# A change to a kernel

A Trainium2 kernel in raw Bass. Each change is traced through the code before it is run; then its result is given, and at the end why.

## The inputs

From the reference program:

~~~python
kernel_name = 'mk_adaln_ffn_d1_seqx_r2_b56b73'
~~~

The reference program's inputs, by name, type and shape:

~~~text
x: float32 [16, 512, 512]
fside_Bx1x1024x16_0: float32 [16, 1, 512, 16]
cond_1024: float32 [16, 512]
L0_cond_W: float32 [512, 512]
L0_cond_fc_bias: float32 [512]
L0_ffn_w_router: float32 [512, 16]
L0_ffn_b_router: float32 [16]
L0_ffn_w1: float32 [2048, 512]
L0_ffn_b1: float32 [2048]
L0_ffn_w2: float32 [512, 2048]
L0_ffn_b2: float32 [512]
~~~

## The kernel

This version passes the check below. Parts that the changes do not touch are left out, as marked.

~~~python
from contextlib import ExitStack
import concourse.bass as bass
from concourse import mybir
P = 128
NB = 16
NTOK = 512
D = 512
NE = 16
KC = D // P
TOPK = 4
ROWS = NB * NTOK
TILE = 512
FULL = (ROWS * TOPK - NE * (TILE - 1) + TILE - 1) // TILE
HALF = TILE // 2
HALVES = (ROWS * TOPK - FULL * TILE + NE * (HALF - 1)) // HALF
NTILE = FULL + (HALVES + 1) // 2
SLOTS = 4 * NB
# ... lines 18 to 24 stand in the diff
NSUM = ROWS // SUM
ZP = 6 * RANK
# ... lines 27 to 32 stand in the diff
AX = mybir.AxisListType
F32 = mybir.dt.float32
F32R = mybir.dt.float32r
BF16 = mybir.dt.bfloat16
I32 = mybir.dt.int32
LOWRANK_SCALE = 1.0 / (512 * 16)
HI, LO = 0, 1
def unlocked_by(j):
    return (j + 19) // 4 - 1 if j < FULL else NB
def chunks(j):
# ... lines 43 to 48 stand in the diff
        if 1 <= s <= SLOTS:
            batch[s - 1] = n
            n += 1
        if 0 <= s - LAG + 1 < NTILE:
            for c in range(chunks(s - LAG + 1)):
                tile[s - LAG + 1, c] = n
# ... lines 55 to 57 left out
def rows_in(j):
    return sum(16 * (experts(i) + 1) for i in range(j % 2, j + 1, 2))
def per_half(j):
    return sum(experts(i) for i in range(j + 1))
def adaln_ffn(nc, xT, xrow, fvT, fuT, cond, fc, wT, wrT, br, w1T, b1T, w2T, b2R, outT):
    with ExitStack() as ctx:
        def sb(name, shape, dt):
            return ctx.enter_context(nc.sbuf_tensor(name, shape, dt))
        def sem(name):
            return ctx.enter_context(nc.semaphore(name))
        xg = nc.dram_tensor("xg", (LREG * NE, W), F32, kind="Internal").ap()
        yt = nc.dram_tensor("yt", (ROWS * TOPK, D), F32, kind="Internal").ap()
        table = nc.dram_tensor("table", (P, 8), I32, kind="Internal").ap()
        gbd = nc.dram_tensor("gbd", (NB, D), F32, kind="Internal").ap()
        w1f = sb("w1f", [P, NE, D], F32)
        w2f = sb("w2f", [P, NE, D], F32)
        w1c = sb("w1c", [P, 2, D], F32R)
        w2c = sb("w2c", [P, 2, D], F32R)
        w2l = sb("w2l", [P, NE, D], F32R)
        xs = sb("xs", [P, 2, KC, 2, NTOK], F32R)
        stx = sb("stx", [P, 4, D], F32)
        grow = sb("grow", [P, 2, 4, W], F32)
        gsb = sb("gsb", [P, KC, 2, TILE], F32R)
        gr = sb("gr", [P, 2, 4, W], F32)
        ys = sb("ys", [P, 2, 4, D], F32)
        hv = sb("hv", [P, TILE], F32)
        hh = sb("hh", [P, TILE], F32R)
        hl = sb("hl", [P, TILE], F32R)
        fu = sb("fu", [ZB, D], F32)
# ... lines 87 to 90 left out
        base = sb("base", [P, NE], BF16)
        tokid = sb("tokid", [P, SLOTS], I32)
# ... lines 93 to 100 left out
        top = sb("top", [P, 4, 8], F32)
        rep = sb("rep", [P, 4, NE + 4], F32)
        keep = sb("keep", [P, 4, NE], BF16)
# ... lines 104 to 110 stand in the diff
        tpair = sb("tpair", [NE, 2], BF16)
        tpos = sb("tpos", [NE, 1], I32)
        tval = sb("tval", [NE, 2, 4], I32)
        thalf = sb("thalf", [NE, 2], I32)
        hoff = sb("hoff", [NE, 2], F32)
        tzero = sb("tzero", [P, 2, 4], I32)
        tabi = sb("tabi", [P, 2, 2, 4], I32)
        order = sb("order", [P, 2], I32)
        above = sb("above", [P, 4, TOPK - 1], F32)
# ... lines 120 to 122 left out
        ids = sb("ids", [P, 6, 4], I32)
        lay = [ctx.enter_context(nc.psum_tensor(f"lay{c}", [P, 512], F32)) for c in range(2)]
        trn = [ctx.enter_context(nc.psum_tensor(f"trn{c}", [P, 512], F32)) for c in range(2)]
        hid = ctx.enter_context(nc.psum_tensor("hid", [P, 512], F32))
        rps = ctx.enter_context(nc.psum_tensor("rps", [P, 512], F32))
        yps = [ctx.enter_context(nc.psum_tensor(f"yps{c}", [P, 512], F32)) for c in range(2)]
        lgs = rep[:, :, 0:NE]
        over, slot, stop8 = lexp, lsub, top
        wrf = ys[:, 1, 0, 0:KC * NE].rearrange("p (k e) -> p k e", k=KC)
        fcr = ys[0:NE, 0, 0, :]
        gb = ys[0:NE, 0, 1, :]
        wst = gr[:, 0, :, 0:D]
        spare, ebase, cnt, fold, fnew, isnew, tover, tdif, twice, tsec, tnum, tskip = (
# ... lines 136 to 139 left out
        uw = w2l[0:ZB, 12, :]
        zs = w2l[0:ZB, 13, :]
        vw = w2l[:, 14, 0:KC * 6 * RANK].rearrange("p (k a h r) -> p k a h r", k=KC, a=3, h=2)
# ... lines 143 to 149 stand in the diff
        xin = ([grow[:, n, 2 * m:2 * m + 2, 0:D] for n in range(2) for m in range(2)]
               + [w2f[:, 2 * m:2 * m + 2, :] for m in range(8)]
               + [w1f[:, 2 * m:2 * m + 2, :] for m in range(8)])
        early = 12
        gri = gr[:, :, :, :].bitcast(I32)
        s_w = [sem(f"s_w_{k}") for k in range(KC)]
# ... lines 156 to 163 stand in the diff
        s_last = [sem(f"s_last_{n}") for n in range(2)]
        s_gr = [sem(f"s_gr_{n}") for n in range(2)]
        g_z, g_id, g_up, g_tok, g_k = (sem(n) for n in ("g_z", "g_id", "g_up", "g_tok", "g_k"))
        p_z, p_w, p_r, p_lt, p_rk, p_cnt, p_pos, p_tn, p_f1, p_y = (
            sem(n) for n in ("p_z", "p_w", "p_r", "p_lt", "p_rk", "p_cnt", "p_pos", "p_tn", "p_f1", "p_y"))
        a_wh, a_xh, a_v, a_u, a_z, a_gel, a_exp, a_wr, a_tn, a_hv, a_hh, a_w1, a_w2, a_p2, a_one, a_y = (
            sem(n) for n in ("a_wh", "a_xh", "a_v", "a_u", "a_z", "a_gel", "a_exp", "a_wr", "a_tn", "a_hv", "a_hh",
                             "a_w1", "a_w2", "a_p2", "a_one", "a_y"))
        v_c, v_gb, v_wl, v_xl, v_v, v_u, v_z, v_wr, v_tn, v_id, v_lg, v_k, v_sub, v_keep, v_ms = (
            sem(n) for n in ("v_c", "v_gb", "v_wl", "v_xl", "v_v", "v_u", "v_z", "v_wr", "v_tn", "v_id", "v_lg",
                             "v_k", "v_sub", "v_keep", "v_ms"))
        v_sv, v_macc, v_ix, v_ta, v_tb, v_hl, v_w1, v_w2, v_p2, v_y, v_one, v_cnt, v_sum = (
            sem(n) for n in ("v_sv", "v_macc", "v_ix", "v_ta", "v_tb", "v_hl", "v_w1", "v_w2", "v_p2", "v_y", "v_one", "v_cnt", "v_sum"))
        block = ctx.enter_context(nc.Block())
        @block.sync
        def _(sp):
            def load_x(s):
                if s >= 4:
                    sp.wait_ge(v_xl, s - 3)
                sp.dma_start(stx[:, s % 4, :], xT[s]).then_inc(s_x[s % 4], 16)
# ... lines 184 to 187 left out
            def load_u(b):
# ... lines 189 to 193 left out
                sp.dma_start(fu[ZP:ZB, :], gbd[b:b + 1, :].broadcast_to([2, D])).then_inc(s_fu, 16)
# ... lines 195 to 204 left out
            sp.wait_ge(v_c, 1)
# ... lines 206 to 212 left out
            def load_tile(j):
                b = unlocked_by(j)
                if j >= FULL:
                    sp.wait_ge(s_tb, 16 * (NB + 2))
                    b = NB - 1
                else:
                    sp.wait_ge(s_tb, 16 * (b + 1))
                n, size = (experts(j), HALF) if j >= FULL else (1, TILE)
                at = []
# ... lines 222 to 230 stand in the diff
                    sp.wait_ge(v_wl, KC)
                else:
                    sp.wait_ge(p_tn, TURN_TILE[j - 2, 3] + 1)
                    sp.wait_ge(v_id, j - 1)
                    sp.wait_ge(v_w1, per_half(j - 2))
                for h in range(n):
                    sp.dma_start(gr[:, j % 2, size // P * h:size // P * (h + 1), :], xg[bass.DynSlice(at[h], size), :].rearrange(
# ... lines 238 to 240 left out
            def load_sum(i):
# ... lines 242 to 244 left out
                sp.dma_start(xin[i % n], xrow[i * SUM:(i + 1) * SUM, :].rearrange(
                    "(p h) d -> p h d", p=P)).then_inc(s_xr[i % n], 16)
            def load_parts(i):
                sp.dma_start(yin[i % len(yin)], yt[i * SUM * TOPK:(i + 1) * SUM * TOPK, :].rearrange(
                    "(p r) d -> p r d", p=P)).then_inc(s_yin[i % len(yin)], 16)
            for s in range(LAG + NTILE):
                b, q = divmod(s, 4)
                j = s - LAG
                if s + 8 < SLOTS:
                    load_x(s + 8)
                if q == 2 and b + 1 < NB:
                    load_u(b + 1)
                if q == 2 and b + 2 < NB:
                    load_v(b + 2)
                if 2 <= s < 2 + NE:
                    sp.dma_start(w1f[:, s - 2, :], w1T[s - 2]).then_inc(s_ws, 16)
# ... lines 261 to 268 stand in the diff
                if s == SLOTS + 16:
                    sp.wait_ge(p_tn, TURN_BATCH[SLOTS - 1] + 1)
                    sp.wait_ge(v_ix, NB)
                    sp.wait_ge(v_p2, NE)
                    sp.wait_ge(v_w2, PRE)
                if SLOTS + 16 <= s < SLOTS + 16 + early:
                    load_sum(s - SLOTS - 16)
            sp.wait_ge(v_w1, per_half(NTILE - 1))
            for i in range(early, len(xin)):
                load_sum(i)
# ... lines 279 to 286 stand in the diff
                                 "(p r) d -> p r d", p=P)[:, 4 * h:4 * h + 4, :]).then_inc(s_last[h], 16)
            for i in range(len(yin)):
                load_parts(i)
            for i in range(NSUM - 1):
# ... lines 291 to 293 left out
                elif i + len(yin) == NSUM - 1:
                    for h in range(2):
                        load_last(h)
                sp.dma_start(outT[i * SUM:(i + 1) * SUM, :].rearrange("(p h) d -> p h d", p=P),
                             ys[:, i // 2 % 2, i % 2 * 2:i % 2 * 2 + 2, :]).then_inc(s_out[i % 4], 16)
# ... lines 299 to 301 left out
            for h in range(2):
                sp.wait_ge(v_sum, 2 * i + 2 * h + 2)
                sp.dma_start(outT[i * SUM:(i + 1) * SUM, :].rearrange("(p h) d -> p h d", p=P)[:, h, :],
                             ys[:, i // 2 % 2, i % 2 * 2 + h, :]).then_inc(s_last[h], 16)
# ... lines 306 to 310 left out
        def _(pool):
            pool.memset(idf[:, :], 0.0).then_inc(g_z, 1)
            pool.memset(upper[:, :], 0.0).then_inc(g_z, 1)
            pool.memset(base[:, :], 0.0).then_inc(g_z, 1)
            pool.memset(tzero[:, :, 0:2], 0).then_inc(g_z, 1)
            pool.memset(tzero[:, :, 2:4], HALF).then_inc(g_z, 1)
            pool.wait_ge(g_z, 5)
            pool.affine_select(out=idf[:, :], in_=idf[:, :], compare_op=ALU.not_equal, fill=1.0, base=0,
# ... lines 319 to 332 stand in the diff
            pool.iota(twice[:, :], [[0, 1]], base=2 * 96, channel_multiplier=2,
                      allow_small_or_imprecise_dtypes=True).then_inc(g_k, 1)
            pool.iota(hoff[:, :], [[HALF, 2]], base=0, channel_multiplier=0,
                      allow_small_or_imprecise_dtypes=True).then_inc(g_k, 1)
            pool.iota(lim[:, :], [[LREG, NE]], base=LREG, channel_multiplier=0,
                      allow_small_or_imprecise_dtypes=True).then_inc(g_k, 1)
            pool.iota(order[:, :], [[1, 2]], base=0, channel_multiplier=2).then_inc(g_k, 1)
            def place_rows(b, q):
                pool.wait_ge(v_ix, b + 1)
                j = 4 * (b - RING + 3) - 1
                if j >= 0:
                    pool.wait_ge(s_gr[j % 2], 32 * (j // 2 + 1))
# ... lines 345 to 352 stand in the diff
                    pool.wait_ge(s_t0, 16)
                else:
                    pool.wait_ge(s_tb, 16 * n)
                if n < NB:
                    pool.indirect_dma_start(out=table, out_offset=bass.IndirectOffsetOnAxis(ap=tpos[:, 0:1], axis=0),
                                            in_=tval[:, :, :].rearrange("e h f -> e (h f)"),
                                            in_offset=None).then_inc(s_tb, 16)
                    return
                for h in range(2):
                    pool.indirect_dma_start(out=table.rearrange("r (h f) -> (r h) f", h=2),
                                            out_offset=bass.IndirectOffsetOnAxis(ap=thalf[:, h:h + 1], axis=0),
                                            in_=tval[:, h, :], in_offset=None).then_inc(s_tb, 16)
            def send(j, c):
                if c % 2 == 0:
                    pool.wait_ge(a_y, 2 * j + c // 2 + 1)
                else:
# ... lines 369 to 387 stand in the diff
            r = [act.alloc_register(f"r_act{n}") for n in range(6)]
            def split_w(k):
                act.wait_ge(s_w[k], 16)
                act.activation(wls[:, k, HI, :], wst[:, k, :], ACT.Copy).then_inc(a_wh, 1)
            def split_x(s):
# ... lines 393 to 396 left out
                act.activation(xs[:, b % 2, :, HI, q * P:(q + 1) * P],
                               stx[:, q, :].rearrange("p (k t) -> p k t", k=KC), ACT.Copy).then_inc(a_xh, 1)
            def split_v(b):
# ... lines 400 to 402 left out
                act.activation(vw[:, :, :, HI, :], fv[:, :, :].unsqueeze(2).broadcast_to([P, KC, 3, RANK]),
                               ACT.Copy).then_inc(a_v, 1)
            def split_u(b):
# ... lines 406 to 408 left out
                act.activation(uw[:, :], fu[:, :], ACT.Copy).then_inc(a_u, 1)
            def split_z(b):
                act.wait_ge(p_z, b + 1)
                if b > 0:
                    act.wait_ge(p_w, 4 * b)
# ... lines 414 to 423 stand in the diff
                if s >= 2:
                    act.wait_ge(p_r, s // 2)
                act.activation(gsa[:, :, HI, h * P:(h + 1) * P],
                               trn[n % 2][:, :].rearrange("p (k t) -> p k t", k=KC), ACT.Copy).then_inc(a_tn, 1)
            def take_tile(j, c):
# ... lines 429 to 432 left out
                act.activation(gsb[:, :, HI, c * P:(c + 1) * P],
                               trn[n % 2][:, :].rearrange("p (k t) -> p k t", k=KC), ACT.Copy).then_inc(a_tn, 1)
            def split_w1(j, h):
# ... lines 436 to 444 left out
                act.activation(w1x[h][:, HI, :], w1f[:, bass.DynSlice(e, 1), :].rearrange("p a d -> p (a d)"),
                               ACT.Copy).then_inc(a_w1, 1)
                return e
            def presplit_w2(e):
                act.wait_ge(p_w, SLOTS)
                act.activation(w2h[:, e, :], w2f[:, e, :], ACT.Copy).then_inc(a_p2, 1)
            def hidden(j, e):
# ... lines 452 to 454 left out
                n = TILE if j < FULL else HALF
                for h in range(len(e)):
                    act.activation(hv[:, h * n:(h + 1) * n], hid[:, h * n:(h + 1) * n], ACT.Relu,
                                   bias=b1c[:, bass.DynSlice(e[h], 1)]).then_inc(a_hv, 1)
            def split_hidden(j):
# ... lines 460 to 462 left out
                n = chunks(j) * P
                act.activation(hh[:, 0:n], hv[:, 0:n], ACT.Copy).then_inc(a_hh, 1)
            def split_w2(j, e):
                if j > 0:
                    act.wait_ge(p_y, 4 * j)
                act.activation(w2c[:, HI, :], w2f[:, bass.DynSlice(e, 1), :].rearrange("p a d -> p (a d)"),
                               ACT.Copy).then_inc(a_w2, 1)
# ... lines 470 to 478 stand in the diff
            for s in range(4):
                split_x(s)
# ... lines 481 to 484 left out
            act.activation(zs[ZP:ZB, :], hv[ZP:ZB, :], ACT.Copy).then_inc(a_one, 1)
            expert = {}
            for s in range(LAG + NTILE + 1):
                b, q = divmod(s, 4)
                j = s - LAG
                if q == 0 and b < NB:
                    split_z(b)
                if s + 4 < SLOTS:
                    split_x(s + 4)
                if q == 1 and b + 1 < NB:
# ... lines 495 to 497 left out
                if q == 2 and 1 <= b <= NB:
                    act.wait_ge(v_sub, b)
                    act.activation(lexp[:, :, :], lsub[:, :, :], ACT.Exp).then_inc(a_exp, 1)
                if s < SLOTS:
                    gelu(s)
                if s == 1:
                    act.wait_ge(s_br, 48)
                    act.activation(wrs[:, :, 0:NE], wrf, ACT.Copy).then_inc(a_wr, 1)
# ... lines 506 to 526 left out
        def _(dve):
            chain = [0]
            def step(ins):
                chain[0] += 1
                ins.then_inc(v_k, 1)
                dve.wait_ge(v_k, chain[0])
# ... lines 533 to 542 left out
            def split_x(s):
                b, q = divmod(s, 4)
                cols = slice(q * P, (q + 1) * P)
                dve.wait_ge(a_xh, s + 1)
                dve.tensor_tensor(xs[:, b % 2, :, LO, cols], stx[:, q, :].rearrange("p (k t) -> p k t", k=KC),
                                  xs[:, b % 2, :, HI, cols].bitcast(F32), ALU.subtract).then_inc(v_xl, 1)
# ... lines 549 to 560 left out
            def take_batch(s):
                n, h = TURN_BATCH[s], s % 2
                dve.wait_ge(a_tn, n + 1)
                dve.tensor_tensor(gsa[:, :, LO, h * P:(h + 1) * P],
                                  trn[n % 2][:, :].rearrange("p (k t) -> p k t", k=KC),
                                  gsa[:, :, HI, h * P:(h + 1) * P].bitcast(F32), ALU.subtract).then_inc(v_tn, 1)
            def take_tile(j, c):
                n = TURN_TILE[j, c]
                dve.wait_ge(a_tn, n + 1)
                dve.tensor_tensor(gsb[:, :, LO, c * P:(c + 1) * P],
                                  trn[n % 2][:, :].rearrange("p (k t) -> p k t", k=KC),
                                  gsb[:, :, HI, c * P:(c + 1) * P].bitcast(F32), ALU.subtract).then_inc(v_tn, 1)
# ... lines 573 to 579 stand in the diff
                                       last, ALU.is_gt))
                step(dve.tensor_reduce(kth[:, :], above[:, :, :], AX.X, ALU.add))
                if j < FULL:
                    dve.tensor_tensor(ids[:, j % 6, :], kth[:, :], gri[:, j % 2, :, D], ALU.add).then_inc(v_id, 1)
                    return
                chain[0] += 1
                dve.tensor_tensor(idd[:, :], kth[:, :], gri[:, j % 2, :, D], ALU.add).then_inc(v_k, 1)
# ... lines 587 to 589 left out
                dve.scalar_tensor_tensor(ids[:, j % 6, :], skip[:, :], float(TOPK * ROWS), idd[:, :],
                                         ALU.mult, ALU.max).then_inc(v_id, 1)
            def logits(b):
# ... lines 593 to 595 left out
                dve.tensor_scalar(lgT[:, :], rps[0:2 * NE, :], brc[:, 0:1], None, ALU.add).then_inc(v_lg, 1)
            def choose(b):
                halves = rps[:, 256:384].rearrange("p (q h e) -> p q e h", q=4, h=2)
                dve.wait_ge(p_lt, b + 1)
                step(dve.tensor_reduce(lgs, halves, AX.X, ALU.add))
# ... lines 601 to 603 left out
            def choose_rest(b):
                dve.wait_ge(a_exp, b + 1)
                step(dve.tensor_reduce(lsum[:, :], lexp[:, :, :], AX.X, ALU.add))
# ... lines 607 to 610 left out
                step(dve.memset(top[:, :, TOPK:8], -1.0))
# ... lines 612 to 616 left out
                dve.tensor_reduce(msum[:, :], keep[:, :, :].rearrange("p q e -> p e q"), AX.X,
                                  ALU.add).then_inc(v_ms, 1)
            def place(b):
# ... lines 620 to 624 left out
                dve.scalar_tensor_tensor(slot[:, :, :], over[:, :, :], -float(LRING), at,
                                         ALU.mult, ALU.add).then_inc(v_sv, 1)
                dve.wait_ge(v_sv, b + 1)
                step(dve.tensor_tensor(slot[:, :, :], slot[:, :, :], keep[:, :, :], ALU.mult))
                dve.wait_ge(v_ms, b + 1)
                dve.tensor_tensor(macc[:, :], macc[:, :], msum[:, :], ALU.add).then_inc(v_macc, 1)
# ... lines 631 to 642 stand in the diff
                dve.wait_ge(v_cnt, b + 1)
                step(dve.tensor_scalar(cmp[:, :], thr[:, :], cnt[:, 0:1], None, ALU.is_le))
                step(dve.tensor_reduce(fnew[:, :], cmp[:, :], AX.X, ALU.add))
                step(dve.tensor_tensor(isnew[:, :], fnew[:, :], fold[:, :], ALU.subtract))
                step(dve.tensor_copy(tpair[:, 0:1], fold[:, :]))
                dve.tensor_copy(tpair[:, 1:2], isnew[:, :]).then_inc(v_ta, 1)
            def partial_tiles():
                step(dve.scalar_tensor_tensor(cnt[:, :], fold[:, :], -float(TILE), cnt[:, :], ALU.mult, ALU.add))
                step(dve.tensor_scalar(isnew[:, :], cnt[:, :], 0.5, None, ALU.is_gt))
                step(dve.tensor_scalar(tsec[:, :], cnt[:, :], HALF + 0.5, None, ALU.is_gt))
                step(dve.tensor_tensor(tnum[:, :], isnew[:, :], tsec[:, :], ALU.add))
                step(dve.tensor_scalar(tpair[:, 0:1], fold[:, :], 2.0, None, ALU.mult))
                dve.tensor_copy(tpair[:, 1:2], tnum[:, :]).then_inc(v_ta, 1)
            def list_ends(n):
# ... lines 657 to 660 left out
                step(dve.tensor_scalar(tover[:, :], fold[:, :], RING - 0.5, -float(LRING), ALU.is_gt, ALU.mult))
                step(dve.scalar_tensor_tensor(tover[:, :], fold[:, :], float(TILE), tover[:, :], ALU.mult, ALU.add))
                step(dve.tensor_tensor(tover[:, :], tover[:, :], ebase[:, :], ALU.add))
            def tile_rows(n):
                dve.wait_ge(p_pos, n + 1)
                list_ends(n)
                step(dve.tensor_tensor(tdif[:, :], rps[0:NE, 452:453], spare[:, :], ALU.subtract))
                step(dve.scalar_tensor_tensor(tpos[:, :], tdif[:, :], isnew[:, 0:1], spare[:, :], ALU.mult, ALU.add))
                step(dve.tensor_tensor(tval[:, :, 1], tover[:, 0:1].broadcast_to([NE, 2]), hoff[:, :], ALU.add))
                step(dve.tensor_scalar(tval[:, :, 3], tover[:, 0:1].broadcast_to([NE, 2]), float(TILE - 1), None, ALU.add))
                dve.tensor_copy(fold[:, :], fnew[:, :]).then_inc(v_tb, 1)
                dve.wait_ge(v_tb, n + 1)
            def half_rows():
                dve.wait_ge(p_pos, NB + 1)
# ... lines 675 to 682 left out
                step(dve.tensor_tensor(tover[:, :], tover[:, :], cnt[:, :], ALU.add))
                step(dve.tensor_copy(tval[:, 0, 1:2], tskip[:, :]))
                step(dve.tensor_scalar(tval[:, 0, 3:4], tskip[:, :], float(HALF - 1), None, ALU.add))
                step(dve.tensor_scalar(tval[:, 1, 1:2], tover[:, :], -float(HALF), None, ALU.add))
                dve.tensor_scalar(tval[:, 1, 3:4], tover[:, :], -1.0, None, ALU.add).then_inc(v_tb, 1)
            def split_w1(j, h):
# ... lines 689 to 694 left out
                dve.tensor_tensor(w1x[h][:, LO, :], w1f[:, bass.DynSlice(e, 1), :].rearrange("p a d -> p (a d)"),
                                  w1x[h][:, HI, :].bitcast(F32), ALU.subtract).then_inc(v_w1, 1)
                return e
            def presplit_w2(e):
                dve.wait_ge(p_r, SLOTS // 2)
                dve.wait_ge(a_p2, e + 1)
                dve.tensor_tensor(w2l[:, e, :], w2f[:, e, :], w2h[:, e, :].bitcast(F32), ALU.subtract).then_inc(v_p2, 1)
            def split_w2(j, e):
                dve.wait_ge(a_w2, j + 1)
                dve.tensor_tensor(w2c[:, LO, :], w2f[:, bass.DynSlice(e, 1), :].rearrange("p a d -> p (a d)"),
                                  w2c[:, HI, :].bitcast(F32), ALU.subtract).then_inc(v_w2, 1)
            def hidden(j):
                dve.wait_ge(a_hh, j + 1)
                n = chunks(j) * P
# ... lines 709 to 717 stand in the diff
                chain[0] += 1
                dve.tensor_tensor(x, x, b2f[:, :].unsqueeze(1).broadcast_to([P, 2, D]), ALU.add).then_inc(v_k, 1)
            def total(i):
                x, y, two = xin[i % len(xin)], yin[i % len(yin)], gr[:, i % 2, :, 0:D]
                dve.wait_ge(s_yin[i % len(yin)], 16 * (i // len(yin) + 1))
                for h in range(2):
                    chain[0] += 1
                    dve.tensor_tensor(two[:, 2 * h:2 * h + 2, :], y[:, 4 * h:4 * h + 2, :], y[:, 4 * h + 2:4 * h + 4, :],
                                      ALU.add).then_inc(v_k, 1)
                dve.wait_ge(v_k, chain[0])
                dve.tensor_tensor(x, x, gr[:, i % 2, 0:4:2, 0:D], ALU.add).then_inc(v_sum, 1)
# ... lines 729 to 731 left out
                dve.tensor_tensor(ys[:, i // 2 % 2, i % 2 * 2:i % 2 * 2 + 2, :], x, gr[:, i % 2, 1:4:2, 0:D],
                                  ALU.add).then_inc(v_sum, 1)
            def total_last(h):
                i = NSUM - 1
                x, y, two = xin[i % len(xin)][:, h, :], yin[i % len(yin)], gr[:, i % 2, 2 * h:2 * h + 2, 0:D]
                dve.wait_ge(s_last[h], 16)
                step(dve.tensor_tensor(two, y[:, 4 * h:4 * h + 2, :], y[:, 4 * h + 2:4 * h + 4, :], ALU.add))
                dve.tensor_tensor(x, x, two[:, 0, :], ALU.add).then_inc(v_sum, 1)
# ... lines 740 to 742 left out
                dve.tensor_tensor(ys[:, i // 2 % 2, i % 2 * 2 + h, :], x, two[:, 1, :], ALU.add).then_inc(v_sum, 1)
            dve.memset(brc[:, :], 0.0).then_inc(v_c, 1)
            dve.memset(ones[:, :], 1.0).then_inc(v_c, 1)
# ... lines 746 to 751 stand in the diff
            dve.tensor_tensor(gb, gb, fcr, ALU.add).then_inc(v_gb, 1)
            split_v(0)
            for s in range(4):
# ... lines 755 to 759 left out
            for s in range(LAG + NTILE + 1):
                b, q = divmod(s, 4)
                j = s - LAG
                if q == 0 and b < NB:
                    split_z(b)
                if q == 2 and 1 <= b <= NB:
                    choose(b - 1)
                if s + 4 < SLOTS:
                    split_x(s + 4)
                if q == 1 and b + 1 < NB:
                    split_v(b + 1)
                if s == 1:
                    dve.wait_ge(s_br, 48)
                    dve.wait_ge(a_wr, 1)
                    dve.tensor_tensor(wrs[:, :, NE:2 * NE], wrf, wrs[:, :, 0:NE].bitcast(F32),
                                      ALU.subtract).then_inc(v_wr, 1)
                if 0 <= j - 1 < PRE:
                    split_w2(j - 1, expert[j - 1][0])
                if 0 <= j + 1 < NTILE:
# ... lines 779 to 791 stand in the diff
                if 1 <= s <= SLOTS:
                    take_batch(s - 1)
                if 0 <= j + 1 < NTILE:
                    expert[j + 1] = []
                for c in range(4):
                    if 0 <= j + 1 < NTILE and c < chunks(j + 1):
                        take_tile(j + 1, c)
                    if 0 <= j - 1 and c % 2 == 1 and c < chunks(j - 1):
                        result(j - 1, c)
                    if 0 <= j + 1 < NTILE and c - 2 + experts(j + 1) in (0, 1) and c < 2:
                        expert[j + 1].append(split_w1(j + 1, c - 2 + experts(j + 1)))
                if q == 3 and b + 1 < NB:
                    split_u(b + 1)
                if 0 <= j < NTILE:
                    hidden(j)
                if SLOTS + 2 <= s < SLOTS + 2 + NE // 2:
                    for e in range(2):
                        presplit_w2(2 * (s - SLOTS - 2) + e)
                if q == 2 and 1 <= b <= NB:
# ... lines 811 to 821 left out
        def _(pe):
            def lowrank_in(b):
# ... lines 824 to 829 left out
                pe.wait_ge(v_xl, 4 * (b + 1))
                for k in range(KC):
                    for h in (HI, LO):
                        last = pe.matmul(hid[0:ZP, :], vw[:, k, :, :, :].rearrange("p a h r -> p (a h r)"),
                                         xs[:, b % 2, k, h, :], start=(k == 0 and h == HI),
                                         stop=(k == KC - 1 and h == LO))
                last.then_inc(p_z, 1)
            def layer(s):
                b, q = divmod(s, 4)
                cols = slice(q * P, (q + 1) * P)
                if s >= 2:
                    pe.wait_ge(a_gel, s - 1)
                for k in range(KC):
                    if s == 0:
                        pe.wait_ge(v_wl, k + 1)
                    for a, h in ((HI, HI), (HI, LO), (LO, HI)):
                        pe.matmul(lay[s % 2][:, :], xs[:, b % 2, k, h, cols], wls[:, k, a, :],
# ... lines 847 to 850 left out
                pe.matmul(lay[s % 2][:, :], zs[:, cols], uw[:, :], start=False, stop=True).then_inc(p_w, 1)
            def turn_batch(s):
                b, q = divmod(s, 4)
                n = TURN_BATCH[s]
                pe.wait_ge(a_gel, s + 1)
# ... lines 856 to 862 stand in the diff
                b, half = divmod(s // 2, 2)
                pe.wait_ge(v_tn, TURN_BATCH[s] + 1)
                if s == 1:
                    pe.wait_ge(v_wr, 1)
# ... lines 867 to 870 left out
                for h in (HI, LO):
                    for k in range(KC):
                        last = pe.matmul(rps[0:2 * NE, half * 256:(half + 1) * 256], wrs[:, k, :], gsa[:, k, h, :],
                                         start=(h == HI and k == 0), stop=(h == LO and k == KC - 1))
                last.then_inc(p_r, 1)
            def turn_logits(b):
                pe.wait_ge(v_lg, b + 1)
                for q in range(4):
                    last = pe.transpose(rps[:, 256 + 2 * q * NE:256 + 2 * (q + 1) * NE], lgT[:, q * P:(q + 1) * P],
                                        idf[0:2 * NE, 0:2 * NE])
# ... lines 881 to 887 stand in the diff
                pe.matmul(o, upper[:, :], keep[:, :, :], start=True, stop=False)
                for q in range(3):
                    pe.matmul(o[:, q + 1:4, :], ones[:, :], keep[:, q:q + 1, :].broadcast_to([P, 3 - q, NE]),
                              start=False, stop=False)
                pe.matmul(o, ones[:, :], macc[:, :].unsqueeze(1).broadcast_to([P, 4, NE]), start=False, stop=False)
                pe.matmul(o, ones[:, :], base[:, :].unsqueeze(1).broadcast_to([P, 4, NE]), start=False, stop=False)
                pe.matmul(o, ones[0:1, :], ones[0:1, 0:4 * NE].rearrange("p (q e) -> p q e", q=4),
                          start=False, stop=True).then_inc(p_rk, 1)
            def counts(b):
                pe.wait_ge(v_macc, b + 1)
                pe.matmul(rps[0:NE, 450:451], macc[:, :], ones[:, 0:1], start=True, stop=True).then_inc(p_cnt, 1)
            def positions(n):
                pe.wait_ge(v_ta, n + 1)
                if n > 0:
                    pe.wait_ge(v_tb, n)
                pe.matmul(rps[0:NE, 452:453], ones[0:NE, 0:NE], tpair[:, 0:1], start=True, stop=False)
                pe.matmul(rps[0:NE, 452:453], upper[0:NE, 0:NE], tpair[:, 1:2], start=False,
                          stop=True).then_inc(p_pos, 1)
            r = [pe.alloc_register(f"r_pe{n}") for n in range(6)]
            expert = {}
            def turn_tile(j, c):
# ... lines 909 to 918 left out
                for k in range(KC):
                    last = pe.transpose(trn[n % 2][:, k * P:(k + 1) * P], gr[:, j % 2, c, k * P:(k + 1) * P],
                                        idf[:, :])
                last.then_inc(p_tn, 1)
            def ffn1(j):
                pe.wait_ge(v_w1, per_half(j))
                pe.wait_ge(a_tn, TURN_TILE[j, chunks(j) - 1] + 1)
                if j > 0:
                    pe.wait_ge(a_hv, per_half(j - 1))
                pe.wait_ge(v_z, min((j + LAG) // 4 + 1, NB))
# ... lines 929 to 935 left out
                pe.wait_ge(v_tn, TURN_TILE[j, chunks(j) - 1] + 1)
                for h, cols in enumerate(parts):
                    for k in range(KC):
                        last = pe.matmul(hid[:, cols], w1x[h][:, HI, k * P:(k + 1) * P], gsb[:, k, LO, cols],
                                         start=False, stop=(h == len(parts) - 1 and k == KC - 1))
                last.then_inc(p_f1, 1)
            def second(j, c):
# ... lines 943 to 945 left out
                return [w[:, bass.DynSlice(e, 1), :].rearrange("p a d -> p (a d)") for w in (w2h, w2l)]
            def ffn2(j, c):
# ... lines 948 to 954 left out
                if n >= 2:
                    pe.wait_ge(a_y if c % 2 == 0 else v_y, n // 2)
                w = second(j, c)
                for i, (hx, a) in enumerate(((hh, HI), (hh, LO), (hl, HI))):
                    last = pe.matmul(yps[c % 2][:, :], hx[:, c * P:(c + 1) * P], w[a],
                                     start=(i == 0), stop=(i == 2))
                last.then_inc(p_y, 1)
            pe.wait_ge(g_id, 1)
            pe.wait_ge(v_c, 5)
            for _ in range(WARM):
                pe.matmul(yps[1][:, 0:P], ones[:, :], ones[:, :], start=True, stop=True)
            for s in range(LAG + NTILE + 1):
                b, q = divmod(s, 4)
                j = s - LAG
                if s < SLOTS:
# ... lines 970 to 984 stand in the diff
                for c in range(4):
                    if 0 <= j + 1 < NTILE and c < chunks(j + 1):
# ... lines 987 to 992 stand in the diff
                    ranks(b - 1)
def kernel(**inputs):
# ... lines 995 to 999 left out
    def lay(v):
        return _np.ascontiguousarray(v)
    f = a["fside_Bx1x1024x16_0"][:, 0]
    arrays = {
        "xT": lay(a["x"].reshape(64, 128, 4, 128).transpose(0, 3, 2, 1).reshape(64, 128, 512)),
        "xrow": lay(a["x"].reshape(8192, 512)),
        "fvT": lay(f.reshape(16, 4, 128, 16).transpose(0, 2, 1, 3)),
        "fuT": lay(_np.broadcast_to(f.transpose(0, 2, 1)[:, None], (16, 6, 16, 512)).reshape(16, 96, 512)),
        "cond": lay(a["cond_1024"].reshape(16, 512)),
        "fc": lay(_np.broadcast_to(a["L0_cond_fc_bias"].reshape(1, 512), (16, 512))),
        "wT": lay(a["L0_cond_W"].transpose(1, 0).reshape(4, 128, 512)),
        "wrT": lay(a["L0_ffn_w_router"].reshape(4, 128, 16).transpose(1, 0, 2)),
        "br": lay(a["L0_ffn_b_router"].reshape(16, 1)),
        "w1T": lay(a["L0_ffn_w1"].reshape(16, 128, 4, 128).transpose(0, 3, 2, 1).reshape(16, 128, 512)),
        "b1T": lay(a["L0_ffn_b1"].reshape(16, 128).transpose(1, 0)),
        "w2T": lay(a["L0_ffn_w2"].transpose(1, 0).reshape(16, 128, 512)),
        "b2R": lay(_np.broadcast_to(a["L0_ffn_b2"].reshape(1, 512), (128, 512))),
    }
    nc = _bacc.Bacc("TRN2", target_bir_lowering=False, num_devices=1, dynamic_dma_scratch_size=2048)
    args = [nc.dram_tensor(n, v.shape, _mybir.dt.from_np(v.dtype), kind="ExternalInput").ap()
            for n, v in arrays.items()]
    args.append(nc.dram_tensor("outT", (8192, 512), _mybir.dt.float32, kind="ExternalOutput").ap())
# ... lines 1022 to 1024 left out
~~~

## The check

Each version is built for the chip and then run in the instruction-level simulator with its race detector on. The run must end, and the outputs must be finite and agree with the reference within bounds. A version can fail by a data race, a semaphore race, a deadlock, NaN or inf, wrong values, a read of memory that it has not written, or a refusal by the build. The simulator fills memory that was never written with NaN and refuses most reads of bytes that still belong to an earlier tile.

## Change 1, to the kernel above

~~~diff
--- before.py
+++ after.py
@@ -18,7 +18,7 @@
 LAG = 28
 RING = 12
 LRING = RING * TILE
-LREG = LRING + TILE
+LREG = LRING + TILE // 2
 W = D + 16
 RANK = 16
 SUM = 256
@@ -27,6 +27,7 @@
 ZB = ZP + 2
 WARM = 48
 PRE = 46
+LATE = 36
 AHEAD = 9
 ALU = mybir.AluOpType
 ACT = mybir.ActivationFunctionType
@@ -43,6 +44,18 @@
     return 2 if j == NTILE - 1 and HALVES % 2 == 1 else 4
 def experts(j):
     return 1 if j < FULL else chunks(j) // 2
+def row_buffer(b):
+    return b % 3 if b < 6 else b % 2
+def rows_sent(b):
+    return 64 * sum(row_buffer(i) == row_buffer(b) for i in range(b + 1))
+def rows_before(b):
+    return max((i for i in range(b) if row_buffer(i) == row_buffer(b)), default=None)
+def result_buffer(j):
+    return j % 2 if j < LATE else (j - LATE) % 3
+def results_sent(j):
+    return 16 * sum(chunks(i) for i in range(j + 1) if result_buffer(i) == result_buffer(j))
+def results_before(j):
+    return max((i for i in range(j) if result_buffer(i) == result_buffer(j)), default=None)
 def turn_counts():
     batch, tile, n = {}, {}, 0
     for s in range(LAG + NTILE):
@@ -104,7 +117,7 @@
         msum = sb("msum", [P, NE], F32)
         macc = sb("macc", [P, NE], BF16)
         lim = sb("lim", [P, NE], F32)
-        ix = sb("ix", [P, 2, 4, TOPK], I32)
+        ix = sb("ix", [P, 3, 4, TOPK], I32)
         thr = sb("thr", [NE, NE], F32)
         cmp = sb("cmp", [NE, NE], F32)
         small = sb("small", [NE, 12], F32)
@@ -143,7 +156,10 @@
         wrs = w2l[:, 14, KC * 6 * RANK:].rearrange("p (k e) -> p k e", k=KC)
         w2h = xs[:, :, :, :, :].rearrange("p n k h t -> p (n k h) t")
         w1x = (w1c, w2c)
-        growi = grow[:, :, :, :].bitcast(I32)
+        grows = [grow[:, n, :, :] for n in range(2)]
+        grows.append(ys[:, :, :, :].rearrange("p n c d -> p (n c d)")[:, 8 * D - 4 * W:].rearrange("p (q w) -> p q w", w=W))
+        growis = [g.bitcast(I32) for g in grows]
+        yss = (ys[:, 0, :, :], ys[:, 1, :, :], stx)
         b2f = hv
         yin = ([w2h[:, 8 * m:8 * m + 8, :].bitcast(F32) for m in range(2)]
                + [w2l[:, 8 * m:8 * m + 8, :].bitcast(F32) for m in range(2)])
@@ -156,8 +172,8 @@
         s_x = [sem(f"s_x_{n}") for n in range(4)]
         s_fv, s_fu, s_c, s_br, s_gb, s_ws, s_t0, s_tb, s_pad, s_b2 = (
             sem(n) for n in ("s_fv", "s_fu", "s_c", "s_br", "s_gb", "s_ws", "s_t0", "s_tb", "s_pad", "s_b2"))
-        s_sc = [[sem(f"s_sc_{n}_{q}") for q in range(4)] for n in range(2)]
-        s_y = [sem(f"s_y_{n}") for n in range(2)]
+        s_sc = [[sem(f"s_sc_{n}_{q}") for q in range(4)] for n in range(3)]
+        s_y = [sem(f"s_y_{n}") for n in range(3)]
         s_yin = [sem(f"s_yin_{n}") for n in range(len(yin))]
         s_xr = [sem(f"s_xr_{n}") for n in range(len(xin))]
         s_out = [sem(f"s_out_{n}") for n in range(4)]
@@ -222,9 +238,10 @@
                 for h in range(n):
                     sp.reg_load(r[2 * (j % 2) + h], table[j:j + 1, 4 * h + 1:4 * h + 2])
                     at.append(sp.snap(r[2 * (j % 2) + h], min_val=0, max_val=LREG * NE - size))
-                for q in range(4):
-                    sp.wait_ge(s_sc[b % 2][q], 64 * (b // 2 + 1))
-                    sp.wait_ge(s_sc[1 - b % 2][q], 64 * ((b - 1) // 2 + 1))
+                for i in range(b + 1):
+                    if i + 3 > b or i == 5:
+                        for q in range(4):
+                            sp.wait_ge(s_sc[row_buffer(i)][q], rows_sent(i))
                 if j >= FULL:
                     sp.wait_ge(s_pad, 16 * NE)
                 if j < 2:
@@ -261,8 +278,8 @@
                     sp.dma_start(w2f[:, s - 2, :], w2T[s - 2]).then_inc(s_ws, 16)
                 if LAG <= s < LAG + 3 * NE and (s - LAG) % 3 == 0:
                     e = (s - LAG) // 3
-                    sp.dma_start(xg[e * LREG:e * LREG + TILE, :],
-                                 xrow.rearrange("r d -> (r d)")[0:TILE * W].rearrange("(r d) -> r d", d=W)
+                    sp.dma_start(xg[e * LREG:e * LREG + HALF, :],
+                                 xrow.rearrange("r d -> (r d)")[0:HALF * W].rearrange("(r d) -> r d", d=W)
                                  ).then_inc(s_pad, 16)
                 if 0 <= j + 2 < NTILE:
                     load_tile(j + 2)
@@ -279,8 +296,8 @@
             sp.wait_ge(v_hl, NTILE)
             sp.dma_start(b2f[:, :], b2R).then_inc(s_b2, 16)
             sp.wait_ge(p_y, 4 * NTILE - 4 + chunks(NTILE - 1))
-            for n in range(2):
-                sp.wait_ge(s_y[n], 16 * sum(chunks(j) for j in range(n, NTILE, 2)))
+            for j in range(NTILE - 3, NTILE):
+                sp.wait_ge(s_y[result_buffer(j)], results_sent(j))
             def load_last(h):
                 sp.dma_start(yin[(NSUM - 1) % len(yin)][:, 4 * h:4 * h + 4, :],
                              yt[(NSUM - 1) * SUM * TOPK:NSUM * SUM * TOPK, :].rearrange(
@@ -319,14 +336,17 @@
                                pattern=[[-1, P]], channel_multiplier=1).then_inc(g_id, 1)
             pool.affine_select(out=upper[:, :], in_=upper[:, :], compare_op=ALU.is_ge, fill=1.0, base=0,
                                pattern=[[-1, P]], channel_multiplier=1).then_inc(g_up, 1)
-            pool.iota(base[0:1, :], [[LREG, NE]], base=TILE, channel_multiplier=0,
-                      allow_small_or_imprecise_dtypes=True).then_inc(g_up, 1)
+            for p, each, first in ((0, LRING, 0), (32, HALF, HALF)):
+                pool.wait_ge(g_up, 1 + p // 32)
+                pool.iota(base[p:p + 1, :], [[each, NE]], base=first, channel_multiplier=0,
+                          allow_small_or_imprecise_dtypes=True).then_inc(g_up, 1)
+            pool.wait_ge(g_up, 3)
             pool.iota(tokid[:, :], [[TOPK * P, SLOTS]], base=0, channel_multiplier=TOPK).then_inc(g_tok, 1)
             pool.iota(thr[:, :], [[TILE, NE]], base=TILE, channel_multiplier=0,
                       allow_small_or_imprecise_dtypes=True).then_inc(g_k, 1)
             pool.iota(spare[:, :], [[0, 1]], base=96, channel_multiplier=1,
                       allow_small_or_imprecise_dtypes=True).then_inc(g_k, 1)
-            pool.iota(ebase[:, :], [[0, 1]], base=TILE, channel_multiplier=LREG,
+            pool.iota(ebase[:, :], [[0, 1]], base=HALF, channel_multiplier=LREG,
                       allow_small_or_imprecise_dtypes=True).then_inc(g_k, 1)
             pool.iota(tval[:, :, 0], [[0, 2]], base=0, channel_multiplier=1).then_inc(g_k, 1)
             pool.memset(tval[:, :, 1:4], 0).then_inc(g_k, 1)
@@ -345,8 +365,8 @@
                     pool.wait_ge(s_gr[1 - j % 2], 32 * ((j - 1) // 2 + 1))
                 for k in range(TOPK):
                     pool.indirect_dma_start(
-                        out=xg, out_offset=bass.IndirectOffsetOnAxis(ap=ix[:, b % 2, q, k:k + 1], axis=0),
-                        in_=grow[:, b % 2, q, :], in_offset=None).then_inc(s_sc[b % 2][q], 16)
+                        out=xg, out_offset=bass.IndirectOffsetOnAxis(ap=ix[:, row_buffer(b), q, k:k + 1], axis=0),
+                        in_=grows[row_buffer(b)][:, q, :], in_offset=None).then_inc(s_sc[row_buffer(b)][q], 16)
             def place_tiles(n):
                 pool.wait_ge(v_tb, n + 1)
                 if n == 0:
@@ -369,19 +389,24 @@
                     pool.wait_ge(v_y, 2 * j + c // 2 + 1)
                 pool.indirect_dma_start(
                     out=yt, out_offset=bass.IndirectOffsetOnAxis(ap=ids[:, j % 6, c:c + 1], axis=0),
-                    in_=ys[:, j % 2, c, :], in_offset=None, bounds_check=ROWS * TOPK - 1,
-                    oob_is_err=False).then_inc(s_y[j % 2], 16)
+                    in_=yss[result_buffer(j)][:, c, :], in_offset=None, bounds_check=ROWS * TOPK - 1,
+                    oob_is_err=False).then_inc(s_y[result_buffer(j)], 16)
             for s in range(LAG + NTILE + 2):
                 b, q = divmod(s, 4)
                 j = s - LAG - 2
+                first = s <= LAG + 2 or SLOTS + 3 <= s
+                if 0 <= s - 7 < SLOTS and first:
+                    place_rows((s - 7) // 4, (s - 7) % 4)
                 if 0 <= j < NTILE:
                     for c in range(chunks(j)):
                         send(j, c)
-                if 0 <= s - 7 < SLOTS:
+                if 0 <= s - 7 < SLOTS and not first:
                     place_rows((s - 7) // 4, (s - 7) % 4)
-                if q == 0 and 2 <= b <= NB + 1:
+                if q == 0 and 2 <= b <= NB:
                     place_tiles(b - 2)
-                if s == 4 * (NB + 1) + 3:
+                if s == 4 * (NB + 1) + 1:
+                    place_tiles(NB - 1)
+                if s == 4 * (NB + 1) + 4:
                     place_tiles(NB)
         @block.scalar
         def _(act):
@@ -414,10 +439,12 @@
                 act.activation(zs[0:ZP, :], hid[0:ZP, :], ACT.Copy, scale=LOWRANK_SCALE).then_inc(a_z, 1)
             def gelu(s):
                 b, q = divmod(s, 4)
-                if b >= 2:
-                    act.wait_ge(s_sc[b % 2][q], 64 * (b // 2))
+                if rows_before(b) is not None:
+                    act.wait_ge(s_sc[row_buffer(b)][q], rows_sent(rows_before(b)))
+                if s == 8:
+                    act.wait_ge(v_wr, 1)
                 act.wait_ge(p_w, s + 1)
-                act.activation(grow[:, b % 2, q, 0:D], lay[s % 2][:, :], ACT.Gelu).then_inc(a_gel, 1)
+                act.activation(grows[row_buffer(b)][:, q, 0:D], lay[s % 2][:, :], ACT.Gelu).then_inc(a_gel, 1)
             def take_batch(s):
                 n, h = TURN_BATCH[s], s % 2
                 act.wait_ge(p_tn, n + 1)
@@ -470,9 +497,14 @@
             def result(j, c):
                 n = 2 * j + c // 2
                 act.wait_ge(p_y, 4 * j + c + 1)
-                if j >= 2:
-                    act.wait_ge(s_y[j % 2], 64 * (j // 2))
-                act.activation(ys[:, j % 2, c, :], yps[c % 2][:, :], ACT.Copy).then_inc(a_y, 1)
+                if results_before(j) is not None:
+                    act.wait_ge(s_y[result_buffer(j)], results_sent(results_before(j)))
+                elif j >= LATE:
+                    act.wait_ge(v_xl, SLOTS)
+                if j == 1:
+                    for q in range(4):
+                        act.wait_ge(s_sc[2][q], rows_sent(5))
+                act.activation(yss[result_buffer(j)][:, c, :], yps[c % 2][:, :], ACT.Copy).then_inc(a_y, 1)
             for dst, src in ((gb, cond), (fcr, fc)):
                 act.dma_start(dst, src).then_inc(s_c, 16)
             split_v(0)
@@ -573,7 +605,7 @@
             def take_ids(j):
                 dve.wait_ge(s_gr[j % 2], rows_in(j))
                 if j >= 6:
-                    dve.wait_ge(s_y[j % 2], 64 * (j // 2 - 2))
+                    dve.wait_ge(s_y[result_buffer(j - 6)], results_sent(j - 6))
                 last = tabi[:, j % 2, :, 3:4].unsqueeze(2).broadcast_to([P, 2, 2, TOPK - 1])
                 step(dve.tensor_tensor(above[:, :, :].rearrange("p (h c) k -> p h c k", h=2),
                                        gri[:, j % 2, :, D + 1:D + 4].rearrange("p (h c) k -> p h c k", h=2),
@@ -631,12 +663,12 @@
                 four(lambda q: dve.max(stop8[:, q, :], slot[:, q, :]))
                 if b == 0:
                     dve.wait_ge(g_tok, 1)
-                if b >= 2:
+                if rows_before(b) is not None:
                     for q in range(4):
-                        dve.wait_ge(s_sc[b % 2][q], 64 * (b // 2))
-                step(dve.tensor_copy(growi[:, b % 2, :, D], tokid[:, 4 * b:4 * b + 4]))
-                step(dve.tensor_scalar(growi[:, b % 2, :, D + 1:D + 4], stop8[:, :, 0:TOPK - 1], -1.0, None, ALU.add))
-                dve.tensor_scalar(ix[:, b % 2, :, :], stop8[:, :, 0:TOPK], -1.0, None, ALU.add).then_inc(v_ix, 1)
+                        dve.wait_ge(s_sc[row_buffer(b)][q], rows_sent(rows_before(b)))
+                step(dve.tensor_copy(growis[row_buffer(b)][:, :, D], tokid[:, 4 * b:4 * b + 4]))
+                step(dve.tensor_scalar(growis[row_buffer(b)][:, :, D + 1:D + 4], stop8[:, :, 0:TOPK - 1], -1.0, None, ALU.add))
+                dve.tensor_scalar(ix[:, row_buffer(b), :, :], stop8[:, :, 0:TOPK], -1.0, None, ALU.add).then_inc(v_ix, 1)
             def full_tiles(b):
                 dve.wait_ge(p_cnt, b + 1)
                 dve.tensor_copy(cnt[:, :], rps[0:NE, 450:451]).then_inc(v_cnt, 1)
@@ -709,9 +741,14 @@
                 dve.tensor_tensor(hl[:, 0:n], hv[:, 0:n], hh[:, 0:n].bitcast(F32), ALU.subtract).then_inc(v_hl, 1)
             def result(j, c):
                 dve.wait_ge(p_y, 4 * j + c + 1)
-                if j >= 2:
-                    dve.wait_ge(s_y[j % 2], 64 * (j // 2))
-                dve.tensor_copy(ys[:, j % 2, c, :], yps[c % 2][:, :]).then_inc(v_y, 1)
+                if results_before(j) is not None:
+                    dve.wait_ge(s_y[result_buffer(j)], results_sent(results_before(j)))
+                elif j >= LATE:
+                    dve.wait_ge(a_xh, SLOTS)
+                if j == 1 or (j == 0 and c == 3):
+                    for q in range(4):
+                        dve.wait_ge(s_sc[2][q], rows_sent(5))
+                dve.tensor_copy(yss[result_buffer(j)][:, c, :], yps[c % 2][:, :]).then_inc(v_y, 1)
             def with_bias(i):
                 dve.wait_ge(s_xr[i % len(xin)], 16 * (i // len(xin) + 1))
                 x = xin[i % len(xin)]
@@ -746,6 +783,7 @@
             dve.memset(macc[:, :], 0.0).then_inc(v_c, 1)
             dve.memset(fold[:, :], 0.0).then_inc(v_c, 1)
             dve.memset(grow[:, :, :, D:W], 0.0).then_inc(v_c, 1)
+            dve.memset(grows[2][:, :, D:W], 0.0).then_inc(v_c, 1)
             dve.memset(hv[ZP:P, :], 1.0).then_inc(v_one, 1)
             step(dve.memset(prob[:, :, :], -1.0))
             dve.wait_ge(s_c, 32)
@@ -779,13 +817,17 @@
                     take_ids(j + 1)
                 if q == 2 and 1 <= b <= NB:
                     choose_rest(b - 1)
-                if q == 3 and 1 <= b <= NB:
+                if q == 3 and 1 <= b < NB:
                     full_tiles(b - 1)
-                if q == 0 and 2 <= b <= NB + 1:
+                if q == 0 and 2 <= b <= NB:
                     tile_rows(b - 2)
+                if s == 4 * (NB + 1):
+                    full_tiles(NB - 1)
                 if s == 4 * (NB + 1) + 1:
+                    tile_rows(NB - 1)
+                if s == 4 * (NB + 1) + 2:
                     partial_tiles()
-                if s == 4 * (NB + 1) + 2:
+                if s == 4 * (NB + 1) + 3:
                     half_rows()
                 if q == 1 and 1 <= b <= NB:
                     logits(b - 1)
@@ -856,7 +898,7 @@
                 if n >= 2:
                     pe.wait_ge(v_tn, n - 1)
                 for k in range(KC):
-                    last = pe.transpose(trn[n % 2][:, k * P:(k + 1) * P], grow[:, b % 2, q, k * P:(k + 1) * P],
+                    last = pe.transpose(trn[n % 2][:, k * P:(k + 1) * P], grows[row_buffer(b)][:, q, k * P:(k + 1) * P],
                                         idf[:, :])
                 last.then_inc(p_tn, 1)
             def router(s):
@@ -881,7 +923,7 @@
                 last.then_inc(p_lt, 1)
             def ranks(b):
                 pe.wait_ge(v_keep, b + 1)
-                pe.wait_ge(g_up, 2)
+                pe.wait_ge(g_up, 3)
                 if b > 0:
                     pe.wait_ge(v_macc, b)
                 o = rps[:, 384:384 + 4 * NE].rearrange("p (q e) -> p q e", q=4)
@@ -970,15 +1012,13 @@
                     if q == 0:
                         lowrank_in(b)
                     layer(s)
-                if q == 0 and 2 <= b <= NB + 1:
+                if q == 0 and 2 <= b <= NB:
                     positions(b - 2)
-                if s == 4 * (NB + 1) + 2:
-                    positions(NB)
                 if s % 2 == 1 and 3 <= s <= SLOTS + 1:
                     router(s - 2)
                 if 1 <= s <= SLOTS:
                     turn_batch(s - 1)
-                if q == 3 and 1 <= b <= NB:
+                if q == 3 and 1 <= b < NB:
                     counts(b - 1)
                 if 0 <= j < NTILE:
                     ffn1(j)
@@ -987,6 +1027,12 @@
                         turn_tile(j + 1, c)
                     if 0 <= j - 1 and c < chunks(j - 1):
                         ffn2(j - 1, c)
+                if s == 4 * NB + 3:
+                    counts(NB - 1)
+                if s == 4 * (NB + 1):
+                    positions(NB - 1)
+                if s == 4 * (NB + 1) + 2:
+                    positions(NB)
                 if q == 1 and 1 <= b <= NB:
                     turn_logits(b - 1)
                 if q == 2 and 1 <= b <= NB:
~~~

### Trace

1. Hunks in order.
 - LREG shrinks from 6656 to 6400 rows. LATE=36 is added, with the helpers row_buffer, rows_sent, rows_before, result_buffer, results_sent and results_before.
 - `ix` gets 3 slots. `grows[2]` aliases the tail of `ys`, and `yss[2]` aliases `stx`.
 - s_sc and s_y get 3 entries.
 - load_tile waits are rewritten. Pads are HALF rows. The final s_y wait is rewritten.
 - Pool: `base` is split over partitions 0 and 32, g_up counts to 3, and ebase starts at HALF. Scatters use the new buffers. place_rows/send order changes, and place_tiles(15) and (16) move.
 - ACT: gelu and result waits. DVE: take_ids, place and result waits, one more memset on v_c, and full_tiles/tile_rows/partial/half moved.
 - PE: transpose source, g_up 3, counts(15), positions(15) and positions(16) moved.

2. Region arithmetic. Row 0 of `base` holds 6144e and row 32 holds 256(e+1), summing to 6400e+256. As bf16 both are exact: 45·2048 and 16·256 at most. The matmul `ones[:, :]` × `base[:, :]` sums all 128 rows, the others being zero. `ebase` = 6400e+256 agrees. `lim` = 6400(e+1) equals 6400e+256+6144, the end of the ring. The largest slot is 102400 = LREG·NE, so no index leaves `xg`.

3. Is a 256-row pad enough? The second half starts at `tover - HALF`. The lines computing `tskip` are left out. If the pair ends at the list end, a count of 257 in two halves starts 255 rows early, and a count of 1 in one half also 255 early. Both stay in the pad. An unused half starts at row 0 and reads 256 rows, exactly the pad of expert 0. Pads end at SP trip 73; tile 49 loads at trip 75 behind `s_pad`.

4. g_up: upper gives 1; the wait for 1 precedes iota row 0, giving 2; the wait for 2 precedes row 32, giving 3. PE waits for 3. The zero memset of `base` is behind `g_z, 5`. Start partition 32 is a quadrant start and the operand is SBUF.

5. Row buffers: batches 0..15 give 0,1,2,0,1,2,0,1,0,1,... Each use adds 4 scatters × 16 = 64 per q. gelu(3,q) waits 64 on buffer 0. Batch 6 waits rows_sent(3)=128, batch 7 waits rows_sent(4)=128, and batch 8 waits rows_sent(6)=192. A buffer's next scatters cannot be issued before this wait, so each threshold has one set of increments.

6. load_tile: tile 0 has b=3 and waits for batches 1, 2, 3 (64, 64, 128); batch 0 is inside the 128. For b=6 it is 4, 5, 6. For b=15 it is 5, 13, 14, 15, and buffers 0, 1 and 2 are all complete. No earlier batch is missed. The same waits cover load_sum overwriting `grow` later on the SP queue.

7. Bytes of `grows[2]`: flat `ys` 4096-2112=1984 to 4095. That covers the last 64 columns of ys[0,3] and all of ys[1]. `gb` and `fcr` lie in 0..1023, outside. `wrf` is flat 2048..2111, inside q=0. Can gelu(8) overwrite `wrf` before it is read? `if s == 8: act.wait_ge(v_wr, 1)` follows the DVE read, and DVE had waited for `a_wr`. That closes it. The new memset covers 2496..2511, 3024.., 3552.. and 4080..4095, none of it `wrf`.

8. v_c: brc, ones, macc, fold and grow make 5, the new memset makes 6. PE's wait for 5 is still met by grow's memset, since Vector is a strict FIFO. PE reads columns 0:D only, so the sixth needs no PE wait. The columns D+4.. are read by the scatter after v_ix, which comes many chained steps later on DVE.

9. Results over `grows[2]`. ACT tile 0 writes ys[0,0] and ys[0,2] (0..511, 1024..1535), outside. DVE chunk 1 is 512..1023; chunk 3 is 1536..2047 and overlaps, and it waits for `s_sc[2][q]` at 128 for all q. Tile 1 waits on both engines. The scatter itself follows v_ix, which follows the transpose and routing of that batch, so PE's read is also ordered.
 Does this block? DVE result(0,3) is in trip 29. The needed place_rows(5,3) is in pool trip 30, ahead of send(0) because `first` holds for s<=30. Pool trip 28 needs tile_rows(5) from DVE trip 28, already passed. No cycle.

10. Result buffers: up to 35 alternate; 36→0 (before 34), 37→1 (before 35), 38→2 (none), 39→0 (before 36). Tile 38 writes `stx` in trip 67; the last split_x(63) is in trip 59. ACT waits `v_xl, SLOTS`, which covers both readers; DVE waits `a_xh, SLOTS` for ACT's reads, and its own reads are covered by its chained `v_k` steps after trip 59. Each reuse waits for exactly its predecessor's total.
 take_ids(j) waits for the send of j-6, which pool performs three trips earlier. FULL=49, HALVES=45, NTILE=72; the final waits for 69, 70, 71 hit buffers 0, 1, 2 with full totals, tile 71 having 2 chunks.

11. Moved tail. PE counts(15) ends trip 67; DVE full_tiles(15) is in 68; PE positions(15) ends 68; DVE tile_rows(15) is in 69; partial_tiles is in 70, PE positions(16) ends 70, half_rows is in 71. Pool writes tables in 69 and 72. Tile 45 loads at SP trip 71 needing s_tb 256; tile 49 at 75 needing 288. Pool trip 72 first sends tile 42, whose results are in trip 71. Each wait looks back to work already reachable.

12. Bank of `rps`: counts(15) waits v_macc 16, after the slot read. positions(15) waits v_ta 16, after `cnt` was copied. positions(16) waits v_tb 16, after column 452 was read. Router and logits stopped by trip 65, ranks by 66. `tpair` is rewritten only after p_pos 16. The `s_tb` wait guarding `tval` is in lines left out.

13. Pool order from s=67: place_rows(15,0) before send(37) needs v_ix 16 from DVE trip 66, whose work does not depend on send(37) beyond earlier sends. From s=31 to 66 the old order remains.

14. Space: the printed large tensors already reach 217 KiB, so room is narrow, and `ix` grows by 64 bytes per partition. Small tensors are partly left out, so no total can be formed and the printed lines show no overflow. Semaphores add up to about 124, under the 256 on the core, of which some are reserved. Indirect DMA sources in `ys` and `stx` are contiguous SBUF rows.

15. Weighing: no fault follows from the printed lines. The riskiest access is DVE's write of ys[0,3] for tile 0 over `grows[2]`, closed by `if j == 1 or (j == 0 and c == 3)` together with the early place_rows. The residual risks are the narrow space and the unseen `tskip` lines. The forecast is that the version passes.

Verdict before the run: it passes the check (chance of passing: 82 in 100).

### Result

The version passed the check. It also gave the right result on a Trainium2 chip.

## Why change 1 passed

A near version failed with a data race:

~~~text
RaceCondition: Serialization hazard (Pool instruction with Q7 core 2 writing SBUF partitions 32-47 then Pool instruction with Q7 core 0 writing SBUF partitions 32-47): the earlier instruction is Pool instruction #12 and engine Pool is only synchronized with Pool instructions through #9 when the current instruction issues; two Q7 cores both reading, or both writing, the same 16 SBUF partitions at the same time can corrupt data and hang the Pool engine (seen on trn2 hardware). Make the Pool engine wait for the earlier instruction's completion before it issues the current one.
Earlier instruction:
[cut]
~~~

From that version to this one:

~~~diff
--- before.py
+++ after.py
@@ -338,6 +338,8 @@
                                pattern=[[-1, P]], channel_multiplier=1).then_inc(g_up, 1)
             for p, each, first in ((0, LRING, 0), (32, HALF, HALF)):
+                pool.wait_ge(g_up, 1 + p // 32)
                 pool.iota(base[p:p + 1, :], [[each, NE]], base=first, channel_multiplier=0,
                           allow_small_or_imprecise_dtypes=True).then_inc(g_up, 1)
+            pool.wait_ge(g_up, 3)
             pool.iota(tokid[:, :], [[TOPK * P, SLOTS]], base=0, channel_multiplier=TOPK).then_inc(g_tok, 1)
             pool.iota(thr[:, :], [[TILE, NE]], base=TILE, channel_multiplier=0,
@@ -393,10 +395,11 @@
                 b, q = divmod(s, 4)
                 j = s - LAG - 2
-                if SLOTS - 4 <= s - 7 < SLOTS:
-                    place_rows(NB - 1, (s - 7) % 4)
+                first = s <= LAG + 2 or SLOTS + 3 <= s
+                if 0 <= s - 7 < SLOTS and first:
+                    place_rows((s - 7) // 4, (s - 7) % 4)
                 if 0 <= j < NTILE:
                     for c in range(chunks(j)):
                         send(j, c)
-                if 0 <= s - 7 < SLOTS - 4:
+                if 0 <= s - 7 < SLOTS and not first:
                     place_rows((s - 7) // 4, (s - 7) % 4)
                 if q == 0 and 2 <= b <= NB:
~~~

The easiest place to break is the Pool setup. The loop over `(0, LRING, 0), (32, HALF, HALF)` makes an `iota` that starts at partition 32, so its Q7 core 0 writes partitions 32-47. The full-height `affine_select` of `upper` starts at 0, so its core 2 writes the same partitions. The rule comes from the message: two Q7 cores must not write the same 16 partitions at once. The Trainium skill's GPSIMD page adds that consecutive Pool instructions are no barrier between cores.

Here `pool.wait_ge(g_up, 1 + p // 32)` waits for `upper` before row 0 and for row 0 before row 32. The later `pool.wait_ge(g_up, 3)` keeps the full-height `tokid` iota behind the row-32 write. The near version has none of these waits. Its message fits the row-32 iota as the current instruction and likely the `upper` select as #12.

The second differing hunk closes a hang (not run). In the near order, pool trip 30 reaches `send(0, 3)` before `place_rows(5, 3)`. That send waits for `v_y` 2, and the DVE result behind it waits for `s_sc[2][3]` at 128, which only that placement completes. `s <= LAG + 2` puts the placement first.

The trace in hindsight. The forecast was right. Step 9 decided most: it found the overlap of DVE's `ys[0,3]` write with `grows[2]`, the 128 waits, and the early placement in pool trip 30 that breaks the cycle. Step 4 quoted the counts 1, 2, 3 on `g_up`, but only as counts and legal starts. It never named two Q7 cores on partitions 32-47, nor the Pool's own wait for 3 ahead of `tokid`, so the risk the near run exposed was not closed by reason. The `tskip` doubt in step 3 and the space doubt in step 14 rested on left-out lines, as did the `tval` guard in step 12; the pass settles them for this run and build.

To carry over. When a change adds a Pool compute instruction whose operand starts at a nonzero partition, map its Q7 cores from that start and check for a completion wait against neighbouring Pool instructions, before and after, that touch the same 16 partitions through another core. When a result wait is put on a scatter, check that the queue issuing the scatter does not first wait for that result.
